# Five-step gated graph network with residual layer norm in raw Bass: per-chunk input-load semaphores, fold evacuation waits, and PE waits ahead of the adjacency products

A Trainium2 kernel in raw Bass, reviewed for correctness before it was run.

## The reference

~~~python
import numpy as np
import jax
import jax.numpy as jnp
def _softmax(x, axis=-1):
    return jax.nn.softmax(x, axis=axis)
def _gelu(x):
    return jax.nn.gelu(x, approximate=True)
def _silu(x):
    return jax.nn.silu(x)
def _sigmoid(x):
    return jax.nn.sigmoid(x)
def _layernorm(x, axis=-1, eps=1e-05):
    m = jnp.mean(x, axis=axis, keepdims=True)
    v = jnp.var(x, axis=axis, keepdims=True)
    return (x - m) / jnp.sqrt(v + eps)
def _scatter_add(tgt, idx, src, axis=0):
    return tgt.at[idx].add(src)
def _segment_sum(src, seg, n):
    return jax.ops.segment_sum(src, seg, n)
kernel_name = 'mk_adj_resnorm_d1_adj_r2_1de125'
def setup_inputs(seed: int=0):
    np.random.seed(seed)
    _w = jnp.asarray
    def _rec_inputs():
        import jax
        import jax.numpy as jnp
        _gk = jax.random.key(seed)
        x = -0.0005207 + 1.001 * jax.random.normal(jax.random.fold_in(_gk, 1), (2048, 256), jnp.float32)
        _a = jax.random.bernoulli(jax.random.fold_in(_gk, 2), 0.0078125, (2048, 2048))
        adj = _a.astype(jnp.int32)
        return (x, adj)
    x, adj = _rec_inputs()
    def _L0_gnn_setup():
        import jax, jax.numpy as jnp
        import numpy as np
        N = 2048
        STATE_DIM = 256
        OUTPUT_DIM = 256
        N_STEPS = 5
        W_STD = 0.02
        def _lin_params(key, out_dim, in_dim):
            W = jax.random.normal(key, (out_dim, in_dim), dtype=jnp.float32) * W_STD
            b = jnp.zeros((out_dim,), dtype=jnp.float32)
            return (W, b)
        key = jax.random.key(seed)
        ks = jax.random.split(key, 10)
        prop_state = jax.random.normal(ks[0], (N, STATE_DIM), dtype=jnp.float32)
        A = jax.random.randint(ks[1], (N, N), 0, 2, dtype=jnp.int64)
        in_W, in_b = _lin_params(ks[2], STATE_DIM, STATE_DIM)
        out_W, out_b = _lin_params(ks[3], STATE_DIM, STATE_DIM)
        r_W, r_b = _lin_params(ks[4], STATE_DIM, 3 * STATE_DIM)
        z_W, z_b = _lin_params(ks[5], STATE_DIM, 3 * STATE_DIM)
        h_W, h_b = _lin_params(ks[6], STATE_DIM, 3 * STATE_DIM)
        o1_W, o1_b = _lin_params(ks[7], STATE_DIM, STATE_DIM)
        o2_W, o2_b = _lin_params(ks[8], OUTPUT_DIM, STATE_DIM)
        return {'prop_state': prop_state, 'A': A, 'in_W': in_W, 'in_b': in_b, 'out_W': out_W, 'out_b': out_b, 'r_W': r_W, 'r_b': r_b, 'z_W': z_W, 'z_b': z_b, 'h_W': h_W, 'h_b': h_b, 'o1_W': o1_W, 'o1_b': o1_b, 'o2_W': o2_W, 'o2_b': o2_b}
    _L0_gnn_all = _L0_gnn_setup()
    _L0_gnn_in = {k: v for k, v in _L0_gnn_all.items() if k in ('in_W', 'in_b', 'out_W', 'out_b', 'r_W', 'r_b', 'z_W', 'z_b', 'h_W', 'h_b', 'o1_W', 'o1_b', 'o2_W', 'o2_b')}
    del _L0_gnn_all
    return {'x': x, 'adj': adj, 'L0_gnn_in_W': _L0_gnn_in['in_W'], 'L0_gnn_in_b': _L0_gnn_in['in_b'], 'L0_gnn_out_W': _L0_gnn_in['out_W'], 'L0_gnn_out_b': _L0_gnn_in['out_b'], 'L0_gnn_r_W': _L0_gnn_in['r_W'], 'L0_gnn_r_b': _L0_gnn_in['r_b'], 'L0_gnn_z_W': _L0_gnn_in['z_W'], 'L0_gnn_z_b': _L0_gnn_in['z_b'], 'L0_gnn_h_W': _L0_gnn_in['h_W'], 'L0_gnn_h_b': _L0_gnn_in['h_b'], 'L0_gnn_o1_W': _L0_gnn_in['o1_W'], 'L0_gnn_o1_b': _L0_gnn_in['o1_b'], 'L0_gnn_o2_W': _L0_gnn_in['o2_W'], 'L0_gnn_o2_b': _L0_gnn_in['o2_b']}
def reference(x, adj, L0_gnn_in_W, L0_gnn_in_b, L0_gnn_out_W, L0_gnn_out_b, L0_gnn_r_W, L0_gnn_r_b, L0_gnn_z_W, L0_gnn_z_b, L0_gnn_h_W, L0_gnn_h_b, L0_gnn_o1_W, L0_gnn_o1_b, L0_gnn_o2_W, L0_gnn_o2_b):
    import jax
    import jax.numpy as jnp
    def _L0_gnn_ref(prop_state, A, in_W, in_b, out_W, out_b, r_W, r_b, z_W, z_b, h_W, h_b, o1_W, o1_b, o2_W, o2_b):
        import jax, jax.numpy as jnp
        import numpy as np
        N = 2048
        STATE_DIM = 256
        OUTPUT_DIM = 256
        N_STEPS = 5
        W_STD = 0.02
        def _lin_params(key, out_dim, in_dim):
            W = jax.random.normal(key, (out_dim, in_dim), dtype=jnp.float32) * W_STD
            b = jnp.zeros((out_dim,), dtype=jnp.float32)
            return (W, b)
        Af = A.astype(prop_state.dtype)
        AfT = Af.T
        state = prop_state
        for _ in range(N_STEPS):
            s_in = state @ in_W.T + in_b
            s_out = state @ out_W.T + out_b
            a_in = Af @ s_in
            a_out = AfT @ s_out
            a = jnp.concatenate([a_in, a_out, state], axis=-1)
            r = jax.nn.sigmoid(a @ r_W.T + r_b)
            z = jax.nn.sigmoid(a @ z_W.T + z_b)
            joined = jnp.concatenate([a_in, a_out, r * state], axis=-1)
            h_hat = jnp.tanh(joined @ h_W.T + h_b)
            state = (1.0 - z) * state + z * h_hat
        out = jnp.tanh(state @ o1_W.T + o1_b) @ o2_W.T + o2_b
        return out
    x = _layernorm(x + _L0_gnn_ref(x, adj, L0_gnn_in_W, L0_gnn_in_b, L0_gnn_out_W, L0_gnn_out_b, L0_gnn_r_W, L0_gnn_r_b, L0_gnn_z_W, L0_gnn_z_b, L0_gnn_h_W, L0_gnn_h_b, L0_gnn_o1_W, L0_gnn_o1_b, L0_gnn_o2_W, L0_gnn_o2_b), axis=-1)
    return x
_drawn_inputs = setup_inputs
def setup_inputs(seed=0):
    import zlib
    import numpy as np
    out = dict(_drawn_inputs(seed))
    spreads = {'L0_gnn_in_b': (0.0, 0.1),
     'L0_gnn_out_b': (0.0, 0.1),
     'L0_gnn_r_b': (0.0, 0.8),
     'L0_gnn_z_b': (0.0, 0.8),
     'L0_gnn_h_b': (0.0, 0.797),
     'L0_gnn_o1_b': (0.0, 0.1),
     'L0_gnn_o2_b': (0.0, 0.1)}
    factors = {'L0_gnn_r_W': 8.0}
    for name, (base, spread) in spreads.items():
        noise = np.random.default_rng([zlib.crc32(name.encode()), seed]).standard_normal(out[name].shape)
        drawn = base * np.exp(spread * noise) if base else spread * noise
        out[name] = jnp.asarray(drawn.astype(out[name].dtype))
    for name, factor in factors.items():
        out[name] = (out[name] * factor).astype(out[name].dtype)
    return out
~~~

## The kernel before

This version failed with a semaphore race:

~~~text
SemaphoreRace: DVE (I-814) waits for semaphore $103 s_x >= 16, which can be met by SP (I-55) (incremented it to 16) and also by SP (I-58) (incremented it to 64): on hardware the wait may pass after either.
~~~

~~~python
import concourse.bass as bass
from concourse import mybir
from contextlib import ExitStack
F32 = mybir.dt.float32
F16 = mybir.dt.float16
F8 = mybir.dt.float8e4
I32 = mybir.dt.int32
U32 = mybir.dt.uint32
ACT = mybir.ActivationFunctionType
ALU = mybir.AluOpType
AX = mybir.AxisListType.X
RMAX = bass.bass_isa.ReduceOp.max
P = 128
N = 2048
D = 256
STEPS = 5
FT = D // P
JT = N // P
CW = 512
CH = N // CW
JC = CW // P
KT = 3 * FT
GD = 3 * D
GT = GD // P
STG = 3
JH = JT - JC
TOP = 2.0 ** 14
SIG_READY = 5
PSC = 1.0 / N
EXP_BITS = 0x7F800000
LN_EPS = 1e-5
PASSES = ((0, 0), (0, 1), (1, 0))
def gnn_program(nc, x, x_t, adj, adj_t, io_w, gate_w, o_w, bias, o2_b, out):
    ctx = ExitStack()
    with ctx:
        def sb(name, shape, dt):
            return ctx.enter_context(nc.sbuf_tensor(name, shape, dt))
        def sem(name):
            return ctx.enter_context(nc.semaphore(name))
        a8 = sb("a8", [P, JT, N], F8)
        at_words = sb("at_words", [P, JT * N // 4], F32)
        at8 = at_words[:, :].bitcast(F8).rearrange("p (j n) -> p j n", j=JT)
        x_nat = at_words[:, JT * N // 8:].rearrange("p (j f) -> p j f", f=D)
        state_n = sb("state_n", [P, JT, 2, D], F16)
        state_t = sb("state_t", [P, FT, N], F32)
        split_t = sb("split_t", [P, 2, FT, N], F16)
        w16 = sb("w16", [P, KT, 2, GD], F16)
        o16 = sb("o16", [P, FT, 2, 2 * D], F16)
        pq_words = sb("pq_words", [P, CH * 2 * FT * CW], F32)
        pq = pq_words[:, :].bitcast(F16).rearrange("p (c q s n) -> p c q s n", c=CH, q=2 * FT, s=2)
        slot_words = 2 * FT * CW
        gw = pq_words[:, 0:KT * GD].rearrange("p (k m) -> p k m", k=KT)
        fold = pq_words[:, KT * GD:KT * GD + 2 * FT * GD].rearrange("p (k m) -> p k m", k=2 * FT)
        next_n = pq_words[:, slot_words:slot_words + JH * D].bitcast(F16) \
            .rearrange("p (j s f) -> p j s f", j=JH, s=2)
        y = pq_words[:, 3 * slot_words:4 * slot_words].rearrange("p (b j f) -> p b j f", b=2, j=JC)
        hid = pq_words[:, slot_words:slot_words + FT * CW].rearrange("p (k n) -> p k n", k=FT)
        hid16 = pq_words[:, slot_words + FT * CW:slot_words + 2 * FT * CW].bitcast(F16) \
            .rearrange("p (k s n) -> p k s n", k=FT, s=2)
        deg_words = sb("deg_words", [P, 2 * N // 2], F32)
        deg = deg_words[:, :].bitcast(F16).rearrange("p (d n) -> p d n", d=2)
        iow = deg_words[:, 0:2 * FT * D].rearrange("p (k m) -> p k m", k=2 * FT)
        ow = deg_words[:, 2 * FT * D:].rearrange("p (k m) -> p k m", k=FT)
        diag_words = sb("diag_words", [P, 2 * JT * P // 2], F32)
        diag = diag_words[:, :].bitcast(F16).rearrange("p (d j m) -> p d j m", d=2, j=JT)
        b2_all = diag_words[:, 0:D]
        tmp = sb("tmp", [P, STG * N], F32)
        stage = tmp[:, :].bitcast(I32).rearrange("p (s n) -> p s n", s=STG)
        pre = tmp[:, 0:3 * CW].rearrange("p (b n) -> p b n", b=3)
        r_buf = tmp[:, 3 * CW:5 * CW].rearrange("p (f n) -> p f n", f=FT)
        z_buf = tmp[:, 5 * CW:7 * CW].rearrange("p (f n) -> p f n", f=FT)
        h_buf = tmp[:, 7 * CW:9 * CW].rearrange("p (f n) -> p f n", f=FT)
        rs16 = tmp[:, 9 * CW:11 * CW].bitcast(F16).rearrange("p (s f n) -> p s f n", s=2, f=FT)
        ident = sb("ident", [P, P], F16)
        ones = sb("ones", [P, P], F16)
        bias_sb = sb("bias_sb", [P, 12], F32)
        degc = sb("degc", [P, 2, JT], F32)
        vdeg = sb("vdeg", [P, 2, GT], F32)
        mx = sb("mx", [P, 12], F32)
        mall = sb("mall", [P, 6], F32)
        scal = sb("scal", [P, 12], F32)
        ln_st = sb("ln_st", [P, JC, 6], F32)
        ln_mv = sb("ln_mv", [P, JC, 2], F32)
        ln_t = sb("ln_t", [P, 4, JC], F32)
        PX, SIG, PW, OMG, OMGP, UG, UO1, UO2, OM1, OM2, T0, T1 = [scal[:, i:i + 1] for i in range(12)]
        bank = [ctx.enter_context(nc.psum_tensor(f"bank{i}", [P, CW], F32)) for i in range(8)]
        gate_bank = bank[4:7]
        tr_bank = bank[7]
        tr16 = tr_bank[:, :].bitcast(F16).rearrange("p (j s f) -> p j s f", j=JC, s=2)
        s_iow, s_gwp, s_gws, s_x, s_xt, s_ow, s_bias, s_b2 = [
            sem(n) for n in ("s_iow", "s_gwp", "s_gws", "s_x", "s_xt", "s_ow", "s_bias", "s_b2")]
        s_adj = [sem(f"s_adj{i}") for i in range(STG)]
        s_cast = sem("s_cast")
        s_const0, s_const = sem("s_const0"), sem("s_const")
        s_mx, s_mall = sem("s_mx"), sem("s_mall")
        s_sc = sem("s_sc")
        s_snh, s_snl = sem("s_snh"), sem("s_snl")
        s_fold, s_fev = sem("s_fold"), sem("s_fev")
        s_wh, s_wl = sem("s_wh"), sem("s_wl")
        s_q0, s_q0h, s_q0l = sem("s_q0"), sem("s_q0h"), sem("s_q0l")
        s_p0, s_p0h, s_p0l = sem("s_p0"), sem("s_p0h"), sem("s_p0l")
        s_diag, s_dg, s_deg = sem("s_diag"), sem("s_dg"), sem("s_deg")
        s_pq, s_pqh, s_pql = sem("s_pq"), sem("s_pqh"), sem("s_pql")
        s_gate = sem("s_gate")
        s_gfree = sem("s_gfree")
        s_pre = sem("s_pre")
        s_act = sem("s_act")
        s_rs, s_rsh, s_rsl = sem("s_rs"), sem("s_rsh"), sem("s_rsl")
        s_d, s_zd, s_new = sem("s_d"), sem("s_zd"), sem("s_new")
        s_sh, s_sl = sem("s_sh"), sem("s_sl")
        s_tr, s_nat = sem("s_tr"), sem("s_nat")
        s_cur = sem("s_cur")
        s_o1, s_hid, s_hh, s_hl = sem("s_o1"), sem("s_hid"), sem("s_hh"), sem("s_hl")
        s_o2, s_y, s_ln, s_norm = sem("s_o2"), sem("s_y"), sem("s_ln"), sem("s_norm")
        s_xr = [sem("s_xr0"), sem("s_xr1")]
        s_xb = sem("s_xb")
        s_out = [sem("s_out0"), sem("s_out1")]
        def cols(c):
            return slice(c * CW, (c + 1) * CW)
        def feat(f):
            return slice(f * P, (f + 1) * P)
        def p0_bank(c, f):
            return (2 * FT + 2 * c + f) % 8
        def store_rows(sp, c):
            sp.wait_ge(s_norm, JC * (c + 1))
            sp.dma_start(out.rearrange("(j p) f -> p j f", p=P)[:, c * JC:(c + 1) * JC, :], y[:, c % 2, :, :]) \
                .then_inc(s_out[c % 2], 16)
        block = ctx.enter_context(nc.Block())
        @block.sync
        def _(sp):
            io_v = io_w.rearrange("(k p) m -> p k m", p=P)
            gw_v = gate_w.rearrange("(k p) m -> p k m", p=P)
            x_v = x.rearrange("(j p) f -> p j f", p=P)
            sp.dma_start(bias_sb[:, :], bias).then_inc(s_bias, 16)
            sp.dma_start(iow, io_v).then_inc(s_iow, 16)
            sp.dma_start(gw[:, 0:2 * FT, :], gw_v[:, 0:2 * FT, :]).then_inc(s_gwp, 16)
            for c in range(CH):
                sp.dma_start(x_nat[:, c * JC:(c + 1) * JC, :], x_v[:, c * JC:(c + 1) * JC, :]).then_inc(s_x, 16)
            def load_rows(k):
                src = adj if k < JT else adj_t
                if k >= STG:
                    sp.wait_ge(s_cast, k - STG + 1)
                sp.dma_start(stage[:, k % STG, :], src[(k % JT) * P:(k % JT + 1) * P, :]) \
                    .then_inc(s_adj[k % STG], 16)
            for k in range(STG):
                load_rows(k)
            sp.dma_start(gw[:, 2 * FT:, :], gw_v[:, 2 * FT:, :]).then_inc(s_gws, 16)
            sp.dma_start(ow, o_w.rearrange("(k p) m -> p k m", p=P)).then_inc(s_ow, 16)
            sp.dma_start(state_t[:, :, :], x_t.rearrange("(f p) n -> p f n", p=P)).then_inc(s_xt, 16)
            for k in range(STG, 2 * JT):
                load_rows(k)
            sp.wait_ge(s_dg, 8)
            sp.dma_start(b2_all, o2_b.partition_broadcast(P)).then_inc(s_b2, 16)
            sp.wait_ge(s_gate, GT * CH)
            for c in range(CH):
                if c >= 2:
                    sp.wait_ge(s_out[c % 2], 16)
                sp.dma_start(y[:, c % 2, :, :], x_v[:, c * JC:(c + 1) * JC, :]).then_inc(s_xr[c % 2], 16)
                if c >= 1:
                    store_rows(sp, c - 1)
            store_rows(sp, CH - 1)
            sp.wait_ge(s_out[0], 16 * CH // 2)
            sp.wait_ge(s_out[1], 16 * CH // 2)
        @block.gpsimd
        def _(pool):
            nc.gpsimd.memset(ident[:, :], 0.0).then_inc(s_const0, 1)
            nc.gpsimd.memset(ones[:, :], 1.0).then_inc(s_const, 1)
            pool.wait_ge(s_const0, 1)
            nc.gpsimd.affine_select(out=ident[:, :], in_=ident[:, :], compare_op=ALU.not_equal, fill=1.0, base=0,
                                    pattern=[[-1, P]], channel_multiplier=1).then_inc(s_const, 1)
            pool.wait_ge(s_mx, 1)
            nc.gpsimd.partition_all_reduce(mall[:, 0:1], mx[:, 0:1], P, RMAX).then_inc(s_mall, 1)
            pool.wait_ge(s_mx, 2)
            nc.gpsimd.partition_all_reduce(mall[:, 1:5], mx[:, 1:5], P, RMAX).then_inc(s_mall, 1)
            pool.wait_ge(s_b2, 16)
            for c in range(CH):
                pool.wait_ge(s_xr[c % 2], 16 * (c // 2 + 1))
                for j in range(JC):
                    last = nc.gpsimd.tensor_tensor(y[:, c % 2, j, :], y[:, c % 2, j, :], b2_all, ALU.add)
                last.then_inc(s_xb, 1)
        @block.scalar
        def _(act):
            for o in range(2 * FT):
                act.wait_ge(s_fold, o + 1)
                nc.scalar.copy(fold[:, o, 0:CW], bank[o][:, :])
                nc.scalar.copy(fold[:, o, CW:GD], bank[4 + o // 2][:, (o % 2) * D:(o % 2 + 1) * D]) \
                    .then_inc(s_fev, 1)
            act.wait_ge(s_fold, 2 * FT + 1)
            nc.scalar.copy(vdeg[:, :, :], bank[6][:, 0:2 * GT].rearrange("p (d m) -> p d m", d=2)).then_inc(s_fev, 1)
            act.wait_ge(s_sc, SIG_READY)
            for c in range(CH):
                nc.scalar.activation(state_n[:, c * JC:(c + 1) * JC, 0, :], x_nat[:, c * JC:(c + 1) * JC, :],
                                     ACT.Copy, scale=SIG).then_inc(s_snh, 1)
            def cast_rows(k):
                act.wait_ge(s_adj[k % STG], 16 * (k // STG + 1))
                if k == JT + JT // 2:
                    act.wait_ge(s_snl, CH)
                dst = a8 if k < JT else at8
                nc.scalar.activation(dst[:, k % JT, :], stage[:, k % STG, :], ACT.Copy,
                                     accum_out=degc[:, k // JT, k % JT:k % JT + 1], saturate=False) \
                    .then_inc(s_cast, 1)
            for k in range(JT):
                cast_rows(k)
            act.wait_ge(s_wl, 2)
            for c in range(CH):
                for f in range(FT):
                    act.wait_ge(s_q0, 2 * c + f + 1)
                    nc.scalar.activation(pq[:, c, FT + f, 0, :], bank[2 * c + f][:, :], ACT.Copy, scale=PSC) \
                        .then_inc(s_q0h, 1)
                cast_rows(JT + c)
            for k in range(JT + CH, 2 * JT):
                cast_rows(k)
            for c in range(CH):
                for f in range(FT):
                    act.wait_ge(s_p0, 2 * c + f + 1)
                    nc.scalar.activation(pq[:, c, f, 0, :], bank[p0_bank(c, f)][:, :], ACT.Copy, scale=PSC) \
                        .then_inc(s_p0h, 1)
            def pq_hi(n, q):
                act.wait_ge(s_pq, 4 * (n - CH) + q + 1)
                nc.scalar.activation(pq[:, 0, q, 0, :], bank[q][:, :], ACT.Copy, scale=PSC).then_inc(s_pqh, 1)
            def nat_out(n, c, f, direct):
                dst = state_n if direct or c == CH - 1 else next_n
                act.wait_ge(s_tr, 2 * n + f + 1)
                nc.scalar.copy(dst[:, c * JC:(c + 1) * JC, :, feat(f)], tr16).then_inc(s_nat, 1)
            def gate_act(n, gi):
                dst = (r_buf, z_buf, h_buf)[gi // FT]
                act.wait_ge(s_pre, GT * n + gi + 1)
                nc.scalar.activation(dst[:, gi % FT, :], pre[:, gi % 3, :], ACT.Tanh if gi >= 2 * FT else ACT.Sigmoid,
                                     bias=bias_sb[:, 4 + gi:5 + gi], scale=UG).then_inc(s_act, 1)
            def gates(n, c, between=()):
                gate_act(n, 0)
                gate_act(n, 1)
                for f in range(FT):
                    act.wait_ge(s_rs, FT * n + f + 1)
                    nc.scalar.activation(rs16[:, 0, f, :], r_buf[:, f, :], ACT.Copy, scale=SIG).then_inc(s_rsh, 1)
                gate_act(n, 2)
                gate_act(n, 3)
                for f in between:
                    nat_out(n - 1, c - 1, f, True)
                gate_act(n, 4)
                gate_act(n, 5)
                for f in range(FT):
                    act.wait_ge(s_new, FT * n + f + 1)
                    nc.scalar.activation(split_t[:, 0, f, cols(c)], state_t[:, f, cols(c)], ACT.Copy, scale=SIG) \
                        .then_inc(s_sh, 1)
            def head_act(c):
                for m in range(FT):
                    act.wait_ge(s_o1, FT * c + m + 1)
                    nc.scalar.activation(hid[:, m, :], bank[4 + m][:, :], ACT.Tanh,
                                         bias=bias_sb[:, 10 + m:11 + m], scale=UO1).then_inc(s_hid, 1)
                for m in range(FT):
                    act.wait_ge(s_hid, FT * c + m + 1)
                    nc.scalar.activation(hid16[:, m, 0, :], hid[:, m, :], ACT.Copy, scale=TOP).then_inc(s_hh, 1)
            def step(t, last, first_direct):
                for c in range(CH):
                    n = CH * t + c
                    if c == 0:
                        nat_out(n - 1, CH - 1, 0, first_direct)
                        nat_out(n - 1, CH - 1, 1, first_direct)
                    pq_hi(n, 0)
                    if c > 0 and not last:
                        nat_out(n - 1, c - 1, 0, False)
                    if c > 0 and last:
                        head_act(c - 1)
                    pq_hi(n, 1)
                    if c > 0 and not last:
                        nat_out(n - 1, c - 1, 1, False)
                    pq_hi(n, 2)
                    pq_hi(n, 3)
                    gates(n, c)
                if last:
                    head_act(CH - 1)
            for c in range(CH):
                gates(c, c, between=range(FT) if c else ())
            with act.Fori(1, STEPS - 1) as t:
                step(t, False, True)
            step(STEPS - 1, True, True)
        @block.vector
        def _(dve):
            chain = [0]
            def link(ins):
                chain[0] += 1
                ins.then_inc(s_sc, 1)
                dve.wait_ge(s_sc, chain[0])
            for c in range(CH):
                dve.wait_ge(s_x, 16 * (c + 1))
                last = nc.vector.tensor_reduce(mx[:, 8 + c:9 + c], x_nat[:, c * JC:(c + 1) * JC, :],
                                               mybir.AxisListType.XY, ALU.max, apply_absolute_value=True)
            link(last)
            nc.vector.tensor_reduce(mx[:, 0:1], mx[:, 8:12], AX, ALU.max).then_inc(s_mx, 1)
            dve.wait_ge(s_mall, 1)
            link(nc.vector.tensor_scalar(T0, mall[:, 0:1], 1.0, None, ALU.max))
            link(nc.vector.tensor_scalar(PX.bitcast(U32), T0.bitcast(U32), EXP_BITS, None, ALU.bitwise_and))
            link(nc.vector.reciprocal(T1, PX))
            link(nc.vector.tensor_scalar(SIG, T1, TOP, None, ALU.mult))
            assert chain[0] == SIG_READY
            for c in range(CH):
                dve.wait_ge(s_snh, c + 1)
                nc.vector.scalar_tensor_tensor(state_n[:, c * JC:(c + 1) * JC, 1, :], x_nat[:, c * JC:(c + 1) * JC, :],
                                               SIG, state_n[:, c * JC:(c + 1) * JC, 0, :], ALU.mult, ALU.subtract) \
                    .then_inc(s_snl, 1)
            dve.wait_ge(s_fev, 2 * FT)
            nc.vector.tensor_reduce(mx[:, 1:2], fold, mybir.AxisListType.XY, ALU.max, apply_absolute_value=True)
            dve.wait_ge(s_gws, 16)
            nc.vector.tensor_reduce(mx[:, 2:3], gw[:, 2 * FT:, :], mybir.AxisListType.XY, ALU.max,
                                    apply_absolute_value=True)
            dve.wait_ge(s_ow, 16)
            nc.vector.tensor_reduce(mx[:, 3:4], ow[:, :, 0:D], mybir.AxisListType.XY, ALU.max,
                                    apply_absolute_value=True)
            nc.vector.tensor_reduce(mx[:, 4:5], ow[:, :, D:2 * D], mybir.AxisListType.XY, ALU.max,
                                    apply_absolute_value=True).then_inc(s_mx, 1)
            dve.wait_ge(s_mall, 2)
            link(nc.vector.tensor_scalar(T0, mall[:, 1:2], 1.0 / PSC, 1e-30, ALU.mult, ALU.max))
            link(nc.vector.tensor_tensor(T1, T0, mall[:, 2:3], ALU.max))
            link(nc.vector.tensor_scalar(PW.bitcast(U32), T1.bitcast(U32), EXP_BITS, None, ALU.bitwise_and))
            link(nc.vector.reciprocal(T0, PW))
            link(nc.vector.tensor_scalar(OMG, T0, TOP, None, ALU.mult))
            link(nc.vector.tensor_scalar(OMGP, T0, TOP / PSC, None, ALU.mult))
            link(nc.vector.tensor_scalar(UG, PW, PX, 1.0 / (TOP * TOP), ALU.mult, ALU.mult))
            for src, om, un in ((mall[:, 3:4], OM1, UO1), (mall[:, 4:5], OM2, UO2)):
                link(nc.vector.tensor_scalar(T0, src, 1e-30, None, ALU.max))
                link(nc.vector.tensor_scalar(un.bitcast(U32), T0.bitcast(U32), EXP_BITS, None, ALU.bitwise_and))
                link(nc.vector.reciprocal(T1, un))
                link(nc.vector.tensor_scalar(om, T1, TOP, None, ALU.mult))
            link(nc.vector.tensor_scalar(T0, UO1, PX, 1.0 / (TOP * TOP), ALU.mult, ALU.mult))
            link(nc.vector.tensor_copy(UO1, T0))
            link(nc.vector.tensor_scalar(T1, UO2, 1.0 / (TOP * TOP), None, ALU.mult))
            link(nc.vector.tensor_copy(UO2, T1))
            dve.wait_ge(s_fev, 2 * FT + 1)
            link(nc.vector.tensor_scalar(vdeg[:, :, :], vdeg[:, :, :], SIG, OMG, ALU.mult, ALU.mult))
            parts = ((w16[:, 0:2 * FT, :, :], fold, OMGP), (w16[:, 2 * FT:, :, :], gw[:, 2 * FT:, :], OMG),
                     (o16[:, :, :, 0:D], ow[:, :, 0:D], OM1), (o16[:, :, :, D:2 * D], ow[:, :, D:2 * D], OM2))
            for i, (dst, src, om) in enumerate(parts):
                nc.vector.tensor_scalar(dst[:, :, 0, :], src, om, None, ALU.mult).then_inc(s_wh, 1)
                dve.wait_ge(s_wh, i + 1)
                nc.vector.scalar_tensor_tensor(dst[:, :, 1, :], src, om, dst[:, :, 0, :], ALU.mult, ALU.subtract) \
                    .then_inc(s_wl, 1)
            dve.wait_ge(s_xt, 16)
            nc.vector.tensor_scalar(split_t[:, 0, :, :], state_t[:, :, :], SIG, None, ALU.mult).then_inc(s_wh, 1)
            dve.wait_ge(s_wh, 5)
            nc.vector.scalar_tensor_tensor(split_t[:, 1, :, :], state_t[:, :, :], SIG, split_t[:, 0, :, :],
                                           ALU.mult, ALU.subtract).then_inc(s_wl, 1)
            def lo_of_psum(c, q, src, done):
                return nc.vector.scalar_tensor_tensor(pq[:, c, q, 1, :], src[:, :], PSC, pq[:, c, q, 0, :],
                                                      ALU.mult, ALU.subtract).then_inc(done, 1)
            dve.wait_ge(s_const, 2)
            def make_diag(d):
                dve.wait_ge(s_cast, JT * (d + 1))
                for j in range(JT):
                    last = nc.vector.tensor_scalar(diag[:, d, j, :], ident[:, :], degc[:, d, j:j + 1], None, ALU.mult)
                last.then_inc(s_diag, 1)
            make_diag(0)
            for c in range(CH):
                for f in range(FT):
                    dve.wait_ge(s_q0h, 2 * c + f + 1)
                    lo_of_psum(c, FT + f, bank[2 * c + f], s_q0l)
            make_diag(1)
            def p0_lo(c):
                for f in range(FT):
                    dve.wait_ge(s_p0h, 2 * c + f + 1)
                    lo_of_psum(c, f, bank[p0_bank(c, f)], s_p0l)
            def deg_out(d):
                for c in range(CH):
                    dve.wait_ge(s_dg, CH * d + c + 1)
                    nc.vector.tensor_copy(deg[:, d, cols(c)], bank[4 + c][:, :]).then_inc(s_deg, 1)
            p0_lo(0)
            p0_lo(1)
            p0_lo(2)
            deg_out(0)
            p0_lo(3)
            deg_out(1)
            dve.wait_ge(s_deg, 2 * CH)
            def gate_pre(n, c, gi):
                g = GT * n + gi
                dve.wait_ge(s_gate, g + 1)
                if not (isinstance(n, int) and n == 0 and gi < 3):
                    dve.wait_ge(s_act, g - 2)
                nc.vector.scalar_tensor_tensor(pre[:, gi % 3, :], deg[:, 0, cols(c)], vdeg[:, 0, gi:gi + 1],
                                               gate_bank[gi % 3][:, :], ALU.mult, ALU.add).then_inc(s_gfree, 1)
                dve.wait_ge(s_gfree, g + 1)
                nc.vector.scalar_tensor_tensor(pre[:, gi % 3, :], deg[:, 1, cols(c)], vdeg[:, 1, gi:gi + 1],
                                               pre[:, gi % 3, :], ALU.mult, ALU.add).then_inc(s_pre, 1)
            def reset_part(n, c):
                for f in range(FT):
                    dve.wait_ge(s_act, GT * n + f + 1)
                    nc.vector.tensor_tensor(r_buf[:, f, :], r_buf[:, f, :], state_t[:, f, cols(c)], ALU.mult) \
                        .then_inc(s_rs, 1)
                for f in range(FT):
                    dve.wait_ge(s_rsh, FT * n + f + 1)
                    nc.vector.scalar_tensor_tensor(rs16[:, 1, f, :], r_buf[:, f, :], SIG, rs16[:, 0, f, :],
                                                   ALU.mult, ALU.subtract).then_inc(s_rsl, 1)
            def update(n, c):
                for f in range(FT):
                    k = FT * n + f + 1
                    dve.wait_ge(s_act, GT * n + 4 + f + 1)
                    nc.vector.tensor_tensor(h_buf[:, f, :], h_buf[:, f, :], state_t[:, f, cols(c)], ALU.subtract) \
                        .then_inc(s_d, 1)
                    dve.wait_ge(s_d, k)
                    nc.vector.tensor_tensor(z_buf[:, f, :], z_buf[:, f, :], h_buf[:, f, :], ALU.mult).then_inc(s_zd, 1)
                    dve.wait_ge(s_zd, k)
                    nc.vector.tensor_tensor(state_t[:, f, cols(c)], state_t[:, f, cols(c)], z_buf[:, f, :], ALU.add) \
                        .then_inc(s_new, 1)
                for f in range(FT):
                    k = FT * n + f + 1
                    dve.wait_ge(s_sh, k)
                    nc.vector.scalar_tensor_tensor(split_t[:, 1, f, cols(c)], state_t[:, f, cols(c)], SIG,
                                                   split_t[:, 0, f, cols(c)], ALU.mult, ALU.subtract) \
                        .then_inc(s_sl, 1)
            def gates(n, c, between=None):
                gate_pre(n, c, 0)
                gate_pre(n, c, 1)
                reset_part(n, c)
                gate_pre(n, c, 2)
                if between:
                    between()
                for gi in range(3, GT):
                    gate_pre(n, c, gi)
                update(n, c)
            def head_lo(c):
                for m in range(FT):
                    dve.wait_ge(s_hh, FT * c + m + 1)
                    nc.vector.scalar_tensor_tensor(hid16[:, m, 1, :], hid[:, m, :], TOP, hid16[:, m, 0, :],
                                                   ALU.mult, ALU.subtract).then_inc(s_hl, 1)
            def residual(c):
                dve.wait_ge(s_xb, c + 1)
                for h in range(2):
                    dve.wait_ge(s_o2, 2 * c + h + 1)
                    rows = y[:, c % 2, 2 * h:2 * h + 2, :]
                    nc.vector.scalar_tensor_tensor(rows, bank[6 + h][:, :].rearrange("p (j f) -> p j f", j=2), UO2,
                                                   rows, ALU.mult, ALU.add).then_inc(s_y, 1)
            ln_chain = [0]
            def ln_link(ins):
                ln_chain[0] += 1
                ins.then_inc(s_ln, 1)
                dve.wait_ge(s_ln, ln_chain[0])
            def layer_norm(c):
                dve.wait_ge(s_y, 2 * c + 2)
                for j in range(JC):
                    last = nc.vector.bn_stats(ln_st[:, j, :], y[:, c % 2, j, :])
                ln_link(last)
                for j in range(JC):
                    last = nc.vector.bn_aggr(ln_mv[:, j, :], ln_st[:, j, :])
                ln_link(last)
                var, a, b, r = [ln_t[:, i, :] for i in range(4)]
                ln_link(nc.vector.tensor_scalar(var, ln_mv[:, :, 1], LN_EPS, None, ALU.add))
                ln_link(nc.vector.tensor_scalar(a.bitcast(U32), var.bitcast(U32), 1, None, ALU.logical_shift_right))
                ln_link(nc.vector.tensor_scalar(r.bitcast(I32), a.bitcast(I32), -1.0, float(0x5F3759DF),
                                                ALU.mult, ALU.add))
                for _ in range(4):
                    ln_link(nc.vector.tensor_tensor(a, r, r, ALU.mult))
                    ln_link(nc.vector.scalar_tensor_tensor(b, a, -0.5, var, ALU.mult, ALU.mult))
                    ln_link(nc.vector.scalar_tensor_tensor(r, b, 1.5, r, ALU.add, ALU.mult))
                for j in range(JC):
                    nc.vector.tensor_scalar(y[:, c % 2, j, :], y[:, c % 2, j, :], ln_mv[:, j, 0:1], r[:, j:j + 1],
                                            ALU.subtract, ALU.mult).then_inc(s_norm, 1)
            def pq_lo(n, q):
                dve.wait_ge(s_pqh, 4 * (n - CH) + q + 1)
                lo_of_psum(0, q, bank[q], s_pql)
            def step(t, last):
                for c in range(CH):
                    n = CH * t + c
                    pq_lo(n, 0)
                    if last and c > 0:
                        head_lo(c - 1)
                    pq_lo(n, 1)
                    pq_lo(n, 2)
                    if last and c > 0:
                        residual(c - 1)
                    pq_lo(n, 3)
                    if c == CH - 1 and not last:
                        dve.wait_ge(s_nat, 2 * n)
                        nc.vector.tensor_copy(state_n[:, 0:JH, :, :], next_n).then_inc(s_cur, 1)
                    gates(n, c, (lambda: layer_norm(c - 1)) if last and c > 0 else None)
                if last:
                    head_lo(CH - 1)
                    residual(CH - 1)
                    layer_norm(CH - 1)
            for c in range(CH):
                gates(c, c)
            with dve.Fori(1, STEPS - 1) as t:
                step(t, False)
            step(STEPS - 1, True)
        @block.tensor
        def _(pe):
            pe.wait_ge(s_iow, 16)
            pe.wait_ge(s_gwp, 16)
            for o in range(2 * FT):
                d, k = o // FT, o % FT
                for dst, lo, hi in ((bank[o][:, :], 0, CW), (bank[4 + o // 2][:, (o % 2) * D:(o % 2 + 1) * D], CW, GD)):
                    for ct in range(FT):
                        last = nc.tensor.matmul(dst, iow[:, FT * d + ct, feat(k)], gw[:, FT * d + ct, lo:hi],
                                                start=ct == 0, stop=ct == FT - 1)
                last.then_inc(s_fold, 1)
            pe.wait_ge(s_bias, 16)
            for d in range(2):
                for m in range(GT):
                    for ct in range(FT):
                        last = nc.tensor.matmul(bank[6][:, d * GT + m:d * GT + m + 1], gw[:, FT * d + ct, feat(m)],
                                                bias_sb[:, FT * d + ct:FT * d + ct + 1],
                                                start=ct == 0, stop=ct == FT - 1)
            last.then_inc(s_fold, 1)
            def adj_mm(dst, adj8, j, part, f, c):
                return nc.tensor.matmul(dst[:, :], state_n[:, j, part, feat(f)], adj8[:, j, cols(c)],
                                        start=j == 0 and part == 0, stop=j == JT - 1 and part == 1)
            pe.wait_ge(s_fev, 2 * FT + 1)
            for j in range(JH):
                if j % JC == 0:
                    pe.wait_ge(s_snh, j // JC + 1)
                    pe.wait_ge(s_snl, j // JC + 1)
                pe.wait_ge(s_cast, j + 1)
                for f in range(FT):
                    for part in range(2):
                        for c in range(CH):
                            adj_mm(bank[2 * c + f], a8, j, part, f, c)
            pe.wait_ge(s_snh, CH)
            pe.wait_ge(s_snl, CH)
            pe.wait_ge(s_cast, JT)
            for c in range(CH):
                for f in range(FT):
                    for j in range(JH, JT):
                        for part in range(2):
                            last = adj_mm(bank[2 * c + f], a8, j, part, f, c)
                    last.then_inc(s_q0, 1)
            for j in range(JH):
                pe.wait_ge(s_cast, JT + j + 1)
                for c in (2, 3, 0, 1):
                    for f in range(FT):
                        if j == 0:
                            pe.wait_ge(s_q0h, p0_bank(c, f) + 1)
                            pe.wait_ge(s_q0l, p0_bank(c, f) + 1)
                        for part in range(2):
                            adj_mm(bank[p0_bank(c, f)], at8, j, part, f, c)
            pe.wait_ge(s_cast, 2 * JT)
            def spread_degrees(d):
                pe.wait_ge(s_diag, d + 1)
                for c in range(CH):
                    if d == 0:
                        pe.wait_ge(s_p0h, c + 1)
                        pe.wait_ge(s_p0l, c + 1)
                    else:
                        pe.wait_ge(s_deg, c + 1)
                    nc.tensor.matmul(bank[4 + c][:, :], ones[:, :], diag[:, d, c * JC:(c + 1) * JC, :],
                                     start=True, stop=True).then_inc(s_dg, 1)
            pe.wait_ge(s_const, 2)
            for c in range(CH):
                for f in range(FT):
                    for j in range(JH, JT):
                        for part in range(2):
                            last = adj_mm(bank[p0_bank(c, f)], at8, j, part, f, c)
                    last.then_inc(s_p0, 1)
                if c == CH - 2:
                    spread_degrees(0)
            spread_degrees(1)
            def products(n, c, q, tiles):
                for j in tiles:
                    for part in range(2):
                        last = adj_mm(bank[q], (at8, a8)[q // FT], j, part, q % FT, c)
                if tiles[-1] == JT - 1:
                    last.then_inc(s_pq, 1)
            def gate_tile(n, c, gi, slot, ready):
                dst = gate_bank[gi % 3]
                adj_k = [0, 1, 2, 3]
                state_k = [4, 5]
                order = state_k + adj_k if gi < 2 * FT else adj_k + state_k
                for i, k in enumerate(order):
                    if k < 2 * FT and gi == 0:
                        ready(k)
                    if k >= 2 * FT and gi == 2 * FT:
                        pe.wait_ge(s_rsh, FT * n + k - 2 * FT + 1)
                        pe.wait_ge(s_rsl, FT * n + k - 2 * FT + 1)
                    for wp, xp in PASSES:
                        if k < 2 * FT:
                            rhs = pq[:, slot, k, xp, :]
                        elif gi < 2 * FT:
                            rhs = split_t[:, xp, k - 2 * FT, cols(c)]
                        else:
                            rhs = rs16[:, xp, k - 2 * FT, :]
                        last = nc.tensor.matmul(dst[:, :], w16[:, k, wp, feat(gi)], rhs,
                                                start=i == 0 and (wp, xp) == PASSES[0],
                                                stop=i == KT - 1 and (wp, xp) == PASSES[-1])
                last.then_inc(s_gate, 1)
            def transposes(n, c, f):
                pe.wait_ge(s_sh, FT * n + f + 1)
                pe.wait_ge(s_sl, FT * n + f + 1)
                if not (isinstance(n, int) and n == 0 and f == 0):
                    pe.wait_ge(s_nat, 2 * n + f)
                for j in range(JC):
                    for part in range(2):
                        last = nc.tensor.transpose(tr16[:, j, part, :],
                                                   split_t[:, part, f, c * CW + j * P:c * CW + (j + 1) * P],
                                                   ident[:, :])
                last.then_inc(s_tr, 1)
            def head_hidden(c):
                n = CH * (STEPS - 1) + c
                for m in range(FT):
                    for k in range(FT):
                        if m == 0:
                            pe.wait_ge(s_sh, FT * n + k + 1)
                            pe.wait_ge(s_sl, FT * n + k + 1)
                        for wp, xp in PASSES:
                            last = nc.tensor.matmul(bank[4 + m][:, :], o16[:, k, wp, feat(m)],
                                                    split_t[:, xp, k, cols(c)],
                                                    start=k == 0 and (wp, xp) == PASSES[0],
                                                    stop=k == FT - 1 and (wp, xp) == PASSES[-1])
                    last.then_inc(s_o1, 1)
            def head_out(c):
                pe.wait_ge(s_hh, FT * (c + 1))
                pe.wait_ge(s_hl, FT * (c + 1))
                if c > 0:
                    pe.wait_ge(s_y, 2 * c)
                for j in range(JC):
                    for k in range(FT):
                        for wp, xp in PASSES:
                            last = nc.tensor.matmul(bank[6 + j // 2][:, (j % 2) * D:(j % 2 + 1) * D],
                                                    hid16[:, k, xp, j * P:(j + 1) * P], o16[:, k, wp, D:2 * D],
                                                    start=k == 0 and (wp, xp) == PASSES[0],
                                                    stop=k == FT - 1 and (wp, xp) == PASSES[-1])
                    if j % 2:
                        last.then_inc(s_o2, 1)
            def gates(n, c, slot, ready, last_step=False, between=None):
                for gi in range(GT):
                    if not (isinstance(n, int) and n == 0 and gi < 3):
                        pe.wait_ge(s_gfree, GT * n + gi - 2)
                    if last_step and c > 0 and gi < 2:
                        pe.wait_ge(s_hid, FT * (c - 1) + gi + 1)
                    if last_step and c > 0 and gi == 2:
                        pe.wait_ge(s_y, 2 * c - 1)
                    gate_tile(n, c, gi, slot, ready)
                    if between:
                        between(gi)
            def step(t, last):
                for c in range(CH):
                    n = CH * t + c
                    if c == 0:
                        pe.wait_ge(s_nat, 2 * n)
                    for q in range(2 * FT):
                        products(n, c, q, range(JH if c == 0 else 0, JT))
                        if c > 0 and not last and q < FT:
                            transposes(n - 1, c - 1, q)
                        if c > 0 and last and q == 0:
                            head_hidden(c - 1)
                        if c > 0 and last and q == 2:
                            head_out(c - 1)
                    def ready(k):
                        pe.wait_ge(s_pqh, 4 * (n - CH) + k + 1)
                        pe.wait_ge(s_pql, 4 * (n - CH) + k + 1)
                    gates(n, c, 0, ready, last_step=last)
                if not last:
                    pe.wait_ge(s_cur, t)
                    start_step(n)
            def start_step(n):
                for q in range(2 * FT):
                    products(n + 1, 0, q, range(0, JH))
                    if q == 1:
                        for f in range(FT):
                            transposes(n, CH - 1, f)
            pe.wait_ge(s_wl, 5)
            pe.wait_ge(s_deg, 2 * CH)
            for c in range(CH):
                def ready(k):
                    if k < FT:
                        pe.wait_ge(s_p0h, 2 * c + k + 1)
                        pe.wait_ge(s_p0l, 2 * c + k + 1)
                def between(gi):
                    if c > 0 and gi in (2, 3):
                        transposes(c - 1, c - 1, gi - 2)
                gates(c, c, c, ready, between=between)
            pe.wait_ge(s_nat, 2 * (CH - 1))
            start_step(CH - 1)
            with pe.Fori(1, STEPS - 1) as t:
                step(t, False)
            step(STEPS - 1, True)
            head_hidden(CH - 1)
            head_out(CH - 1)
def kernel(x, adj, L0_gnn_in_W, L0_gnn_in_b, L0_gnn_out_W, L0_gnn_out_b, L0_gnn_r_W, L0_gnn_r_b, L0_gnn_z_W,
           L0_gnn_z_b, L0_gnn_h_W, L0_gnn_h_b, L0_gnn_o1_W, L0_gnn_o1_b, L0_gnn_o2_W, L0_gnn_o2_b):
    import numpy as np
    import concourse.bacc as bacc
    from concourse.bass_utils import run_bass_kernel_spmd
    x, adj = np.asarray(x), np.asarray(adj)
    gates = [np.asarray(w) for w in (L0_gnn_r_W, L0_gnn_z_W, L0_gnn_h_W)]
    biases = (L0_gnn_in_b, L0_gnn_out_b, L0_gnn_r_b, L0_gnn_z_b, L0_gnn_h_b, L0_gnn_o1_b)
    arrays = {
        "x": x,
        "x_t": x.T,
        "adj": adj,
        "adj_t": adj.T,
        "io_w": np.concatenate([np.asarray(L0_gnn_in_W), np.asarray(L0_gnn_out_W)], axis=0),
        "gate_w": np.concatenate([w.T for w in gates], axis=1),
        "o_w": np.concatenate([np.asarray(L0_gnn_o1_W).T, np.asarray(L0_gnn_o2_W).T], axis=1),
        "bias": np.concatenate([np.asarray(b).reshape(FT, P).T for b in biases], axis=1),
        "o2_b": np.asarray(L0_gnn_o2_b),
    }
    arrays = {name: np.ascontiguousarray(a) for name, a in arrays.items()}
    nc = bacc.Bacc("TRN2", target_bir_lowering=False, num_devices=1)
    args = [nc.dram_tensor(f"in_{name}", a.shape, mybir.dt.from_np(a.dtype), kind="ExternalInput").ap()
            for name, a in arrays.items()]
    out = nc.dram_tensor("out", (N, D), F32, kind="ExternalOutput").ap()
    gnn_program(nc, *args, out)
    r = run_bass_kernel_spmd(nc, [{f"in_{name}": a for name, a in arrays.items()}], core_ids=[0])
    return r.results[0]["out"]
~~~

## The change

The kernel keeps both adjacency orientations in SBUF as fp8. It folds the in/out projections into the gate weights and runs five gated steps with fp16 high/low splits and three-pass matmuls, then the output head and layer norm. The revision gives each of the four `x_nat` chunk loads its own semaphore, so each wait names one transfer. It makes ScalarE wait until both halves of a shared fold bank are written before copying. It also puts an unfused nop after two PE waits that guard freshly written `state_n`, so no weight load runs ahead of them.

~~~diff
--- before.py
+++ after.py
@@ -86,10 +86,11 @@
         bank = [ctx.enter_context(nc.psum_tensor(f"bank{i}", [P, CW], F32)) for i in range(8)]
         gate_bank = bank[4:7]
         tr_bank = bank[7]
         tr16 = tr_bank[:, :].bitcast(F16).rearrange("p (j s f) -> p j s f", j=JC, s=2)
-        s_iow, s_gwp, s_gws, s_x, s_xt, s_ow, s_bias, s_b2 = [
-            sem(n) for n in ("s_iow", "s_gwp", "s_gws", "s_x", "s_xt", "s_ow", "s_bias", "s_b2")]
+        s_iow, s_gwp, s_gws, s_xt, s_ow, s_bias, s_b2 = [
+            sem(n) for n in ("s_iow", "s_gwp", "s_gws", "s_xt", "s_ow", "s_bias", "s_b2")]
+        s_x = [sem(f"s_x{c}") for c in range(CH)]
         s_adj = [sem(f"s_adj{i}") for i in range(STG)]
         s_cast = sem("s_cast")
         s_const0, s_const = sem("s_const0"), sem("s_const")
         s_mx, s_mall = sem("s_mx"), sem("s_mall")
@@ -134,9 +135,10 @@
             sp.dma_start(bias_sb[:, :], bias).then_inc(s_bias, 16)
             sp.dma_start(iow, io_v).then_inc(s_iow, 16)
             sp.dma_start(gw[:, 0:2 * FT, :], gw_v[:, 0:2 * FT, :]).then_inc(s_gwp, 16)
             for c in range(CH):
-                sp.dma_start(x_nat[:, c * JC:(c + 1) * JC, :], x_v[:, c * JC:(c + 1) * JC, :]).then_inc(s_x, 16)
+                sp.dma_start(x_nat[:, c * JC:(c + 1) * JC, :], x_v[:, c * JC:(c + 1) * JC, :]) \
+                    .then_inc(s_x[c], 16)
             def load_rows(k):
                 src = adj if k < JT else adj_t
                 if k >= STG:
                     sp.wait_ge(s_cast, k - STG + 1)
@@ -180,9 +182,9 @@
                 last.then_inc(s_xb, 1)
         @block.scalar
         def _(act):
             for o in range(2 * FT):
-                act.wait_ge(s_fold, o + 1)
+                act.wait_ge(s_fold, 2 * (o // 2) + 2)
                 nc.scalar.copy(fold[:, o, 0:CW], bank[o][:, :])
                 nc.scalar.copy(fold[:, o, CW:GD], bank[4 + o // 2][:, (o % 2) * D:(o % 2 + 1) * D]) \
                     .then_inc(s_fev, 1)
             act.wait_ge(s_fold, 2 * FT + 1)
@@ -282,9 +284,9 @@
                 chain[0] += 1
                 ins.then_inc(s_sc, 1)
                 dve.wait_ge(s_sc, chain[0])
             for c in range(CH):
-                dve.wait_ge(s_x, 16 * (c + 1))
+                dve.wait_ge(s_x[c], 16)
                 last = nc.vector.tensor_reduce(mx[:, 8 + c:9 + c], x_nat[:, c * JC:(c + 1) * JC, :],
                                                mybir.AxisListType.XY, ALU.max, apply_absolute_value=True)
             link(last)
             nc.vector.tensor_reduce(mx[:, 0:1], mx[:, 8:12], AX, ALU.max).then_inc(s_mx, 1)
@@ -632,8 +634,9 @@
                 for c in range(CH):
                     n = CH * t + c
                     if c == 0:
                         pe.wait_ge(s_nat, 2 * n)
+                        pe.nop(nofuse=True)
                     for q in range(2 * FT):
                         products(n, c, q, range(JH if c == 0 else 0, JT))
                         if c > 0 and not last and q < FT:
                             transposes(n - 1, c - 1, q)
@@ -646,8 +649,9 @@
                         pe.wait_ge(s_pql, 4 * (n - CH) + k + 1)
                     gates(n, c, 0, ready, last_step=last)
                 if not last:
                     pe.wait_ge(s_cur, t)
+                    pe.nop(nofuse=True)
                     start_step(n)
             def start_step(n):
                 for q in range(2 * FT):
                     products(n + 1, 0, q, range(0, JH))
~~~

## The check

The check is the build for the chip, then a run in the instruction-level simulator with its race detector on. The run must end, and the outputs must be finite and agree with the reference within bounds. The ways it can end:

A. it passes
B. a data race: two accesses to the same memory (SBUF, PSUM or DRAM) that nothing orders, a PSUM bank conflict among them
C. a semaphore race: a wait that different increments can meet, or an increment or clear that is not ordered with a wait and can change what the wait sees
D. deadlock or hang: instructions wait on each other for ever, whether the build finds the cycle, the simulator stops, or the run times out
E. NaN or inf turns up in an output or on the way
F. wrong values: finite, but they differ from the reference by more than the check allows
G. a read of memory that was never written or still holds another tile's data, or an access out of bounds
H. the build refuses the kernel: no space, an operand or instruction that the hardware rules do not allow, or a check of the builder such as low-precision accumulation
I. the chip stops the program with an error

## The review, before the run

**Changed places**
- `s_x[c]`: one DMA, one wait of 16 each. Only DVE waits on them. ScalarE reads `x_nat` after `s_sc >= 5`, which DVE reaches after all four waits.
- Fold: `bank[4 + o // 2]` holds the halves of two values of `o`. The wait `2 * (o // 2) + 2` gives 2, 2, 4, 4. ScalarE reads banks 0, 1, 4 while PE writes 2, 3, 5, and reads 2, 3, 5 while PE writes 6. PE reuses them after `s_fev >= 5`.
- `pe.nop(nofuse=True)` follows the waits on `s_nat` and `s_cur`, where the next stationary operand is `state_n`. Elsewhere the last wait guards a moving operand or a bank, or the first weight has an earlier wait. Transposes wait `s_sh` first and `head_out` waits `s_hh` first. Before the loop, `start_step(CH - 1)` first loads `state_n` row 0, already covered by `s_nat >= 5`.

**Other DMA semaphores**
- `s_adj`: load k+3 waits for `s_cast >= k + 1`, after the wait on load k.
- `s_xr`, `s_out`: each second transfer follows a wait on the first through `s_norm` or `s_out`. The final waits are 32.
- Every compute semaphore has one incrementing engine.

**Aliases**
- `x_nat` and `at8` rows 8–15: cast 24 waits `s_snl >= 4`.
- `gw`/`fold` and `pq`: ScalarE waits `s_wl >= 2`; PE's reads ended by `s_fold = 5`.
- `next_n` (words 2048–5119), `hid`/`hid16` (2048–4095) and `y` (6144–8191): `y` loads after `s_gate >= 24`, when step 0 is done with slot 3. `hid` follows the last `next_n` copy through PE.
- `b2_all` over `diag`: loaded after `s_dg >= 8`.
- `pre`, `r_buf` and the rest over `stage`: DVE has waited `s_cast >= 32`.

**PSUM**
- First adjacency pass to second: `s_q0h`/`s_q0l >= p0_bank + 1` matches drain order 0–7.
- Degree spread into bank 4+c waits for `c + 1` drains; the second-pass drain order starts at bank 4, so this is right.
- Gate g waits `s_gfree >= g - 2`, with three banks. `pre` has the same distance through `s_act`.
- Loop products reuse banks 0–3 after `ready(k)` waited on both readers of the previous chunk.
- Last step: banks 4 and 5 return through `s_hid`, bank 6 through `s_y >= 2c - 1`, bank 7 through `s_y >= 2c`.
- Half-bank groups run one after another, so a later start flag clears only finished groups' bits (the Trainium skill, "PSUM — Partial Sum Buffer").

**Loop counts**
- At t=1, c=3, n=7: `s_nat >= 14` equals two copies for each of chunks 0–6.
- At n=16: `s_nat >= 32`. `s_cur` is 1, 2, 3.
- `s_pq` rises only when a group reaches tile 15, four per chunk, matching `4 * (n - CH) + q + 1`.
- The DVE copy into `state_n` follows `pq_lo(n, 3)`, so all products have read the old rows.

**Deadlock**
- Step 0: the f=1 transpose needs the f=0 copy, which needs gate 3, already issued by PE.
- Last step: `residual(2)` needs `s_xb >= 3`, hence store 0, hence `layer_norm(0)`, two chunks earlier.

**Numerics**
- Power-of-two scales keep fp16 values below 32768. Degrees are exact in fp16. Low parts retain about 22 bits together.
- Fold orientation, in/out order and degree bias match the reference. Layer norm adds eps before four Newton steps.

**Space:** about 212,000 bytes per partition against about 208 KiB; the parent already built.

**Least trust:** PE waits in front of weight loads, because the remedy assumes the unfused nop holds the wait and that `s_sh`/`s_hh` are not merged into the matmul. Second: `degc`, written only by `accum_out`. If that output added to old memory it would add to memory that was never written, but it is used as a per-row sum that overwrites. The parent stopped early, so later phases rest on reading alone.

Chances: A 70, B 9, C 5, D 3, E 2, F 5, G 1, H 4, I 1.

Forecast: A.

## The result

The version passed the check.

## Why

The parent run settles one place. Its report says that a wait on `s_x >= 16` could be met by the first chunk's increment and also by a later one that reached 64. Four DMAs were in flight on one semaphore, so the value 16 named no single transfer. The Trainium skill, "DMA: Bandwidth & Descriptors", gives the reason: each transfer's engines finish independently, so a later DMA's early increments can fill an earlier one's count. Now each load ends in `.then_inc(s_x[c], 16)`, and DVE waits with `dve.wait_ge(s_x[c], 16)`. Only one DMA feeds each counter. ScalarE and Pool do not wait on it. They follow DVE through `s_sc` and `s_mx`.

The other DMA counters that are used more than once already kept one transfer in flight at a time. `load_rows(k)` waits `s_cast >= k - STG + 1`, and the cast that meets it comes after the wait on the previous load of that slot. No two loads of one `s_adj` slot are in flight together.

The second edit concerns the fold banks. `bank[4 + o // 2]` takes two values of `o`, in columns 0–255 and 256–511. With the old wait `o + 1`, ScalarE could read the left half of bank 4 while PE wrote the right half, and disjoint columns of one bank still collide. The new wait gives 2, 2, 4, 4, so PE has moved to another bank before either half is read. The parent run does not show whether the old wait would have been reported, because it stopped on `s_x`.

Other PSUM hand-overs hold by count, among them:
- `p0_bank(c, f)` drains in the order 4, 5, 6, 7, 0, 1, 2, 3. Bank `4 + c` is therefore the drain numbered c + 1, which is what `pe.wait_ge(s_p0h, c + 1)` and its low partner ask for.
- Three gate banks and `s_gfree >= GT * n + gi - 2` mean that gate g waits for the release of gate g − 3. Waiting for one release fewer would let PE overwrite a bank that DVE still reads.
- In the last step banks 4 and 5 return through `s_hid`, bank 6 through `s_y >= 2 * c - 1`, and bank 7 through `s_y >= 2 * c`.

In the loop, new rows 0–11 go to `next_n`, because the current step's products still read `state_n`. DVE copies them only after `pq_lo(n, 3)` and `s_nat >= 2 * n`. PE then waits `s_cur >= t`, which is 1, 2, 3. Writing them straight into `state_n` would mix old and new states within one step.

The aliases hold through waits as well. `x_nat` begins at row 8 of `at8`, and cast 24, the first to reach that row, waits `s_snl >= CH`.

For the numbers, power-of-two scales keep fp16 high parts below 32768, and each low part takes the remainder. The pass shows that the output stays within bounds. It gives no error figure.

Three edits arrived together. The `s_x` edit is tied to a printed report. The runs shown do not separate the fold wait from the two `pe.nop(nofuse=True)` lines. A version without the nops: not run.

## On a chip

The Trainium skill, "TensorE: Matmul & The Clock Gate", says that the PE can pull weight loads ahead of in-flight matmuls; whether the unfused nop holds such a load behind `s_nat` and `s_cur` on silicon rests on nothing shown. Real DMA completion order also stays open, since only the simulator ran.

## The review in hindsight

The forecast was right. The deciding step was to work the changed waits out as numbers: one DMA and one wait value per `s_x[c]`, and "The wait `2 * (o // 2) + 2` gives 2, 2, 4, 4", set against the bank PE writes at each count. It then carried the same counting into the loop and the last step, which the parent run gave no evidence about.

Its PSUM list is not complete. One hand-over that it leaves out is this: banks 4–7 pass from the degree spread to the gates and transposes of step 0. The first three gates skip the `s_gfree` wait and the first transpose skips the `s_nat` wait. The line that closes this is `pe.wait_ge(s_deg, 2 * CH)`, placed before those loops. The omission did not change the outcome.

Its doubt about the nops stays open: the pass does not show that they were needed, nor that they hold a weight load back on a chip.

## What to carry to other kernels

When several DMAs can be in flight on one semaphore, an intermediate count names none of them; give each its own counter, or wait for the earlier one before issuing the next. When two matmul groups share a PSUM bank and quadrant, let the reader wait until both are written, because disjoint columns of one bank and quadrant still collide. After a parent that stopped early, count every later phase afresh, since its run says nothing about them.
